# Retimed dispatch layout, vector-engine room, clock-holding matmuls and late relu placement in a step-scheduled AdaLN recurrent and MoE kernel

A Trainium2 kernel in raw Bass, reviewed for correctness before it was run.

## The reference

~~~python
import numpy as np
import jax
import jax.numpy as jnp
def _softmax(x, axis=-1):
    return jax.nn.softmax(x, axis=axis)
def _gelu(x):
    return jax.nn.gelu(x, approximate=True)
def _silu(x):
    return jax.nn.silu(x)
def _sigmoid(x):
    return jax.nn.sigmoid(x)
def _layernorm(x, axis=-1, eps=1e-05):
    m = jnp.mean(x, axis=axis, keepdims=True)
    v = jnp.var(x, axis=axis, keepdims=True)
    return (x - m) / jnp.sqrt(v + eps)
def _scatter_add(tgt, idx, src, axis=0):
    return tgt.at[idx].add(src)
def _segment_sum(src, seg, n):
    return jax.ops.segment_sum(src, seg, n)
kernel_name = 'mk_adaln_d1_jaxref_r8_7c14a1'
def setup_inputs(seed: int=0):
    np.random.seed(seed)
    _w = jnp.asarray
    def _L0_attn_setup():
        import jax, jax.numpy as jnp
        import numpy as np
        DIM, SSM, RNN = (128, 64, 128)
        key = jax.random.key(seed)
        ks = jax.random.split(key, 16)
        s = 0.02
        B, N = (8, 256)
        return {'x': jax.random.normal(ks[0], (B, N, DIM), jnp.float32), 'A': jax.random.normal(ks[1], (SSM, SSM), jnp.float32) * s, 'Bw': jax.random.normal(ks[2], (SSM, DIM), jnp.float32) * s, 'Bb': jnp.zeros((SSM,), jnp.float32), 'Cw': jax.random.normal(ks[3], (DIM, SSM), jnp.float32) * s, 'Cb': jnp.zeros((DIM,), jnp.float32), 'Dw': jax.random.normal(ks[4], (DIM, DIM), jnp.float32) * s, 'Db': jnp.zeros((DIM,), jnp.float32), 'W_ih': jax.random.normal(ks[5], (3 * RNN, DIM), jnp.float32) * s, 'b_ih': jnp.zeros((3 * RNN,), jnp.float32), 'W_hh': jax.random.normal(ks[6], (3 * RNN, RNN), jnp.float32) * s, 'b_hh': jnp.zeros((3 * RNN,), jnp.float32), 'proj_w': jax.random.normal(ks[7], (DIM, RNN), jnp.float32) * s, 'proj_b': jnp.zeros((DIM,), jnp.float32), 'gate_w': jax.random.normal(ks[8], (2, DIM), jnp.float32) * s, 'gate_b': jnp.zeros((2,), jnp.float32)}
    _L0_attn_in = _L0_attn_setup()
    def _L0_ffn_setup():
        import jax, jax.numpy as jnp
        import numpy as np
        B, S, H, E, DFF = (4, 512, 128, 8, 512)
        key = jax.random.key(seed)
        k0, k1, k2, k3 = jax.random.split(key, 4)
        hidden_states = jax.random.normal(k0, (B, S, H), dtype=jnp.float32)
        gate_w = jax.random.normal(k1, (E, H), dtype=jnp.float32) * 0.02
        w1 = jax.random.normal(k2, (E, H, DFF), dtype=jnp.float32) * 0.02
        b1 = jnp.zeros((E, DFF), dtype=jnp.float32)
        w2 = jax.random.normal(k3, (E, DFF, H), dtype=jnp.float32) * 0.02
        b2 = jnp.zeros((E, H), dtype=jnp.float32)
        return {'hidden_states': hidden_states, 'gate_w': gate_w, 'w1': w1, 'b1': b1, 'w2': w2, 'b2': b2}
    _L0_ffn_in = _L0_ffn_setup()
    _L0_c = _w((lambda *s: np.random.randn(*s).astype(np.float32) * 0.05)(8, 128))
    _L0_wmod = _w((lambda *s: np.random.randn(*s).astype(np.float32) * 0.05)(128, 6 * 128) * 128 ** (-0.5))
    _d = {'L0_attn_x': _L0_attn_in['x'], 'L0_attn_A': _L0_attn_in['A'], 'L0_attn_Bw': _L0_attn_in['Bw'], 'L0_attn_Bb': _L0_attn_in['Bb'], 'L0_attn_Cw': _L0_attn_in['Cw'], 'L0_attn_Cb': _L0_attn_in['Cb'], 'L0_attn_Dw': _L0_attn_in['Dw'], 'L0_attn_Db': _L0_attn_in['Db'], 'L0_attn_W_ih': _L0_attn_in['W_ih'], 'L0_attn_b_ih': _L0_attn_in['b_ih'], 'L0_attn_W_hh': _L0_attn_in['W_hh'], 'L0_attn_b_hh': _L0_attn_in['b_hh'], 'L0_attn_proj_w': _L0_attn_in['proj_w'], 'L0_attn_proj_b': _L0_attn_in['proj_b'], 'L0_attn_gate_w': _L0_attn_in['gate_w'], 'L0_attn_gate_b': _L0_attn_in['gate_b'], 'L0_ffn_gate_w': _L0_ffn_in['gate_w'], 'L0_ffn_w1': _L0_ffn_in['w1'], 'L0_ffn_b1': _L0_ffn_in['b1'], 'L0_ffn_w2': _L0_ffn_in['w2'], 'L0_ffn_b2': _L0_ffn_in['b2'], 'L0_c': _L0_c, 'L0_wmod': _L0_wmod}
    _x0 = _d['L0_attn_x']
    _d['L0_attn_x'] = jax.random.normal(jax.random.fold_in(jax.random.key(seed), 1), (8, 512, 128), dtype=_x0.dtype)
    del _x0
    return _d
def reference(L0_attn_x, L0_attn_A, L0_attn_Bw, L0_attn_Bb, L0_attn_Cw, L0_attn_Cb, L0_attn_Dw, L0_attn_Db, L0_attn_W_ih, L0_attn_b_ih, L0_attn_W_hh, L0_attn_b_hh, L0_attn_proj_w, L0_attn_proj_b, L0_attn_gate_w, L0_attn_gate_b, L0_ffn_gate_w, L0_ffn_w1, L0_ffn_b1, L0_ffn_w2, L0_ffn_b2, L0_c, L0_wmod):
    def _L0_attn_ref(x, A, Bw, Bb, Cw, Cb, Dw, Db, W_ih, b_ih, W_hh, b_hh, proj_w, proj_b, gate_w, gate_b):
        import jax, jax.numpy as jnp
        import numpy as np
        DIM, SSM, RNN = (128, 64, 128)
        B, N, D = x.shape
        R = W_hh.shape[1]
        bx = jnp.einsum('bnd,sd->bns', x, Bw) + Bb
        dx = jnp.einsum('bnd,ed->bne', x, Dw) + Db
        gx = jax.nn.sigmoid(jnp.einsum('bnd,gd->bng', x, gate_w) + gate_b)
        ih = jnp.einsum('bnd,rd->bnr', x, W_ih) + b_ih
        bx_t = jnp.swapaxes(bx, 0, 1)
        dx_t = jnp.swapaxes(dx, 0, 1)
        gx_t = jnp.swapaxes(gx, 0, 1)
        ih_t = jnp.swapaxes(ih, 0, 1)
        h_ssm0 = jnp.zeros((B, A.shape[0]), x.dtype)
        h_rnn0 = jnp.zeros((B, R), x.dtype)
        def step(carry, inp):
            h_ssm, h_rnn = carry
            bxt, dxt, gxt, iht = inp
            h_ssm = jax.nn.silu(h_ssm @ A.T + bxt)
            y_ssm = h_ssm @ Cw.T + Cb + dxt
            hh = h_rnn @ W_hh.T + b_hh
            i_r, i_z, i_n = jnp.split(iht, 3, axis=-1)
            h_r, h_z, h_n = jnp.split(hh, 3, axis=-1)
            r = jax.nn.sigmoid(i_r + h_r)
            z = jax.nn.sigmoid(i_z + h_z)
            n = jnp.tanh(i_n + r * h_n)
            h_rnn = (1.0 - z) * n + z * h_rnn
            y_rnn = h_rnn @ proj_w.T + proj_b
            fused = gxt[:, :1] * y_ssm + gxt[:, 1:2] * y_rnn
            return ((h_ssm, h_rnn), fused)
        _, out = jax.lax.scan(step, (h_ssm0, h_rnn0), (bx_t, dx_t, gx_t, ih_t))
        return jnp.swapaxes(out, 0, 1)
    def _L0_ffn_ref(hidden_states, gate_w, w1, b1, w2, b2):
        import jax, jax.numpy as jnp
        import numpy as np
        B, S, H, E, DFF = (4, 512, 128, 8, 512)
        b, s, h = hidden_states.shape
        x = hidden_states.reshape(-1, h)
        gate_logits = x @ gate_w.T
        gate_probs = jax.nn.softmax(gate_logits, axis=-1)
        expert_idx = jnp.argmax(gate_probs, axis=-1)
        expert_w = jnp.take_along_axis(gate_probs, expert_idx[:, None], axis=1)[:, 0]
        out = jnp.zeros_like(x)
        n_experts = w1.shape[0]
        for e in range(n_experts):
            ye = jax.nn.relu(x @ w1[e] + b1[e]) @ w2[e] + b2[e]
            sel = (expert_idx == e)[:, None]
            out = out + jnp.where(sel, ye * expert_w[:, None], 0.0)
        return out.reshape(b, s, h)
    x = L0_attn_x
    mod = (_silu(L0_c) @ L0_wmod).reshape(L0_c.shape[0], 6, 1, -1)
    sa, ca, ga, sb, cb, gb = (mod[:, 0], mod[:, 1], mod[:, 2], mod[:, 3], mod[:, 4], mod[:, 5])
    ga = (2 * (ga >= 0) - 1) * jnp.maximum(jnp.abs(ga), 0.25)
    gb = (2 * (gb >= 0) - 1) * jnp.maximum(jnp.abs(gb), 0.25)
    h = _layernorm(x, axis=-1) * (1 + ca) + sa
    x = x + ga * _L0_attn_ref(h, L0_attn_A, L0_attn_Bw, L0_attn_Bb, L0_attn_Cw, L0_attn_Cb, L0_attn_Dw, L0_attn_Db, L0_attn_W_ih, L0_attn_b_ih, L0_attn_W_hh, L0_attn_b_hh, L0_attn_proj_w, L0_attn_proj_b, L0_attn_gate_w, L0_attn_gate_b)
    h = _layernorm(x, axis=-1) * (1 + cb) + sb
    x = x + gb * _L0_ffn_ref(h, L0_ffn_gate_w, L0_ffn_w1, L0_ffn_b1, L0_ffn_w2, L0_ffn_b2)
    return x
_drawn_inputs = setup_inputs
def setup_inputs(seed=0):
    import zlib
    import numpy as np
    out = dict(_drawn_inputs(seed))
    spreads = {'L0_attn_Bb': (0.0, 0.8),
     'L0_attn_Cb': (0.0, 0.571),
     'L0_attn_Db': (0.0, 0.614),
     'L0_attn_b_ih': (0.0, 0.8),
     'L0_attn_b_hh': (0.0, 0.8),
     'L0_attn_proj_b': (0.0, 0.582),
     'L0_attn_gate_b': (0.0, 0.8),
     'L0_ffn_b1': (0.0, 0.8),
     'L0_ffn_b2': (0.0, 0.8)}
    factors = {'L0_attn_A': 8.0,
     'L0_attn_Bw': 8.0,
     'L0_attn_Cw': 8.0,
     'L0_attn_W_ih': 8.0,
     'L0_attn_W_hh': 8.0,
     'L0_attn_proj_w': 8.0,
     'L0_attn_gate_w': 8.0,
     'L0_ffn_gate_w': 8.0,
     'L0_ffn_w1': 8.0,
     'L0_ffn_w2': 8.0}
    for name, (base, spread) in spreads.items():
        noise = np.random.default_rng([zlib.crc32(name.encode()), seed]).standard_normal(out[name].shape)
        drawn = base * np.exp(spread * noise) if base else spread * noise
        out[name] = jnp.asarray(drawn.astype(out[name].dtype))
    for name, factor in factors.items():
        out[name] = (out[name] * factor).astype(out[name].dtype)
    return out
~~~

## The kernel before

This version passed the check below.

Parts that the change does not touch are left out, as marked.

~~~python
import concourse.bass as bass
from concourse import mybir
from contextlib import ExitStack
F32 = mybir.dt.float32
BF16 = mybir.dt.bfloat16
I32 = mybir.dt.int32
U32 = mybir.dt.uint32
ALU = mybir.AluOpType
ACT = mybir.ActivationFunctionType
AX = mybir.AxisListType
P = 128
B = 8
T = 16
NT = 32
SSM = 64
E = 8
FC = 4
EPS = 1e-5
BANK = 512
COLS = 64
S_WIDE = 128
KB = 3
W_HH, W_IH, W_B, W_DG = 0, 3 * P, 6 * P, 7 * P
W_PROJ = W_DG + P + 2
W_ROUTE = W_PROJ + P
W_MOD = W_ROUTE + E
W_ALL = W_MOD + 6 * P
BI_ALL = 2 * P + 2
CB_N, CB_IH, CB_HH = 0, 2, 5
CB_ALL = 8
C_ID, C_SCORE = 0, P
C_ALL = C_SCORE + E
Y_S, Y_G, Y_R = 0, P, P + 2
SEED_STEPS = 5
WG_R, WG_Z, WG_N, WG_M = 0, P, 2 * P, 3 * P
WG_PARTS = 4
BIAS_STEPS = 9
SIZE = [6, 7, 7, 7, 5]
NG = len(SIZE)
FIRST = [sum(SIZE[:k]) for k in range(NG)]
GMAX = max(SIZE)
SMAX = GMAX + E - 1
SLOT0 = [sum(SIZE[:k]) + k * (E - 1) for k in range(NG + 1)]
NSLOT = SLOT0[NG]
DISPATCH_STEPS = 10
PLACE_STEPS = 5
ROUTE_STEPS = 6
BLOCKS = -(-(E * GMAX + E - 1) // FC) * FC
NBUF = 7
RING = 12
NO = 4
W_EXP = 2 * FC * P + FC + P
ENDED = (2, 2, 0, 0, 0, 0, 0, 0, 0, 1, 1, 0, 0, 0, 1, 0)
NEXT = (0, 0, 0, 0, 0, 0, 0, 1, 1, 0, 0, 1, 1, 1, 0, 0)
ROOM = 2
PICK = ("ABCXD", "BDCAX")
DVE_COST = (270, 215)
DVE_ROOM = (0, 0, 0, 215, 0, 270, 270, 0, 215, 0, 0, 0, 0, 270, 270, 215)
DVE_EARLY = {2: 15, 4: 15, 9: 23, 10: 23}
ACT_ROOM = (1, 1, 1, 1, 2, 1, 2, 1, 1, 1, 2, 2, 1, 1, 2, 2)
def taken(u):
    return (ENDED[u % T] if u >= T else 0) + (NEXT[u % T] if u < (NT - 1) * T else 0)
def group_of_tile(j):
    return max(k for k in range(NG) if FIRST[k] <= j)
FIXED0 = SLOT0[NG - 1]
EXTRA0 = FIXED0 + E
def fixed_expert(n):
    return n - FIXED0 if FIXED0 <= n < EXTRA0 else None
def turn(n):
    return n if n < FIXED0 else n - E
def slot_of_turn(q):
    return q if q < FIXED0 else q + E
def group_of_slot(n):
    return max(k for k in range(NG) if SLOT0[k] <= n)
LEFT_END = (NT + 1) * T + T
def last_tile(k):
    return FIRST[k] + SIZE[k] - 1
def place_at(j, n):
    if j == NT - 1:
        return (j + 2) * T - 1
    if n < 2:
        return (j + 2) * T - 1
    return (j + 2) * T + (n - 2 if j + 2 < NT else 0)
def dispatch_at(k, n):
    at = (last_tile(k) + 2) * T
    return at + (2 + n if at < NT * T else 12 + n // 2)
def scatter_at(j):
    if j == NT - 1:
        return (j + 2) * T - 1
    return (j + 2) * T + (4 if j + 2 < NT else 0)
def rows_at(k):
    return dispatch_at(k, DISPATCH_STEPS - 1) + 1
def order_of_units(k):
    first, end = SLOT0[k], SLOT0[k + 1]
    todo = [("X", first, 0)]
    for n in range(first, end):
        todo += [("A", n, 0), ("A", n, 1)]
        if n > first:
            todo += [("B", n - 1, 0), ("B", n - 1, 1)]
        if k == NG - 1 and n + 1 < end:
            todo += [("X", n + 1, 0)]
        todo += [("C", n, 0), ("C", n, 1)]
        if k < NG - 1 and n + 1 < end:
            todo += [("X", n + 1, 0)]
        todo += [("D", n, 0), ("D", n, 1)]
    return todo + [("B", end - 1, 0), ("B", end - 1, 1)]
def schedule():
    at, on_act, ready, act_ops, dve_used, relu_open = {}, set(), {}, {}, {}, set()
    def may(event, u, place):
        return event in ready and ready[event] <= (u, place)
    def ok(unit, u, place, first):
        kind, n, h = unit
        new = n == first
        if kind == "X":
            return new or may(("C", n - 1, 0), u, place)
        if kind == "A":
            return may(("X", n, 0), u, place) and (new or (may(("C", n - 1, h), u, place) and ("D", n - 1, h) in ready))
        if kind == "C":
            return may(("A", n, h), u, place) and ("A", n, 1) in ready and (new or ("B", n - 1, h) in ready)
        if kind == "D":
            return may(("A", n, h), u, place) and (new or may(("B", n - 1, 1), u, place))
        return may(("C", n, h), u, place) and ("D", n, 1) in ready
    def dve_room(u):
        return 270 if u // T < DVE_EARLY.get(u % T, 0) else DVE_ROOM[u % T]
    def home(unit, u, place):
        kind, n, h = unit
        if kind == "D" or unit[0::2] == ("B", 0):
            return "PE"
        if (kind == "B" or kind != "X" and h) and dve_used.get(u, 0) + DVE_COST[kind == "B"] <= dve_room(u):
            return "DVE"
        if kind != "B" and act_ops.get(u + (place > 0), 0) < ACT_ROOM[(u + (place > 0)) % T]:
            return "ACT"
        return None
    u = 0
    for k in range(NG - 1):
        first, end = SLOT0[k], SLOT0[k + 1]
        head = {"X": [], "A": [], "B": [], "C": [], "D": []}
        for unit in order_of_units(k):
            head[unit[0]].append(unit)
        u = max(rows_at(k) + 4, u)
        while any(head.values()) and u < NT * T:
            place = 0
            while place < ROOM - taken(u):
                for kind in PICK[place > 0]:
                    unit = head[kind][0] if head[kind] else None
                    where = home(unit, u, place) if unit and ok(unit, u, place, first) else None
                    if where:
                        break
                else:
                    break
                head[kind].pop(0)
                at.setdefault(u, []).append(unit)
                ready[unit] = (u, place + 1)
                if where == "ACT":
                    act_ops[u + (place > 0)] = act_ops.get(u + (place > 0), 0) + 1
                    ready[unit] = (u + (place > 0) + 1, 0)
                    if unit[2]:
                        on_act.add(unit)
                if where == "DVE":
                    dve_used[u] = dve_used.get(u, 0) + DVE_COST[kind == "B"]
                    ready[unit] = (u + 1, 1)
                if kind in "AC" and unit[2]:
                    relu_open.update(range(u, ready[unit][0] + ready[unit][1]))
                place += 1
            u += 1
    def room(u):
        return 2 if u < (NT + 1) * T or u > LEFT_END else 3
    u, used = NT * T, 0
    for k in range(NG):
        if k < NG - 1 and rows_at(k) + 4 > u:
            u, used = rows_at(k) + 4, 0
        for i, what in enumerate(order_of_units(k)):
            if what in ready:
                continue
            if i == 1:
                u, used = u + 1, 0
            while used >= room(u):
                u, used = u + 1, 0
            at.setdefault(u, []).append(what)
            used += 1
            if k < NG - 1 and what[0] in "AC" and what[2]:
                on_act.add(what)
    return at, on_act, relu_open
def pre_steps():
    pre, rstd = {}, {}
    for j in range(1, NT):
        at = (j - 1) * T
        steps = (at + 2, at + 3, at + 4, at + 5) if j < 3 else (at - 7, at - 6, at, at + 1)
        for part, u in enumerate(steps):
            pre.setdefault(u, []).append((j, part))
        rstd.setdefault(steps[1], []).append(j)
    return pre, rstd
PRE_AT, RSTD_AT = pre_steps()
UNITS, ON_ACT, RELU_OPEN = schedule()
Y_STEP = {n: u for u, what in UNITS.items() for kind, n, second in what if kind == "B" and second}
Y_AT = {u: n for n, u in Y_STEP.items()}
def final_steps():
    gather, final, u, f = {}, {}, 0, 0
    for k in range(NG):
        done = Y_STEP[SLOT0[k + 1] - 1]
        for i in range(SIZE[k]):
            u = max(u + 1, done + 4)
            if u < NT * T:
                u += min((14 - u) % T, (5 - u) % T if k >= 2 else T)
            if u >= NT * T:
                u = max(u, gather[FIRST[k] + i - 1] + (6 if k < NG - 1 else 3), NT * T + 13)
            gather[FIRST[k] + i] = u
            f = max(f + 1, u + (4 if u < NT * T else 12), NT * T + 18 if u + 4 >= NT * T else 0)
            final[FIRST[k] + i] = f
    return gather, final
GATHER_AT, FINAL_AT = final_steps()
OUT_AT = {j: u + (0 if u + 2 > NT * T else 2 if u % T == 2 else 1) for j, u in FINAL_AT.items()}
TAIL = NT * T + 1
TAIL_X = TAIL + 1
X_STEP = {n: u for u, what in UNITS.items() for kind, n, second in what if kind == "X"}
U_END = max(max(FINAL_AT.values()), max(UNITS)) + 4
def adaln_kernel(nc, x, silu_in, weights, ssm_weights, w1, b1, w2, b2, col_bias, bias_a, bias_b,
                 bias_const, const, out):
    ctx = ExitStack()
    with ctx:
        def sb(name, shape, dt=F32):
            return ctx.enter_context(nc.sbuf_tensor(name, shape, dt))
        def bank(name):
            return ctx.enter_context(nc.psum_tensor(name, [P, 512], F32))
        def sem(name):
            return ctx.enter_context(nc.semaphore(name))
        x_sb = sb("x_sb", [P, NT * P])
        w_sb = sb("w_sb", [P, W_ALL])
        ws_sb = sb("ws_sb", [P, 2 * P])
        w_all = sb("w_all", [P, E, W_EXP])
        wx = sb("wx", [P, NBUF, W_EXP])
        wx1, wx2 = wx[:, :, 0:FC * P], wx[:, :, FC * P:2 * FC * P]
        bx1, bx2 = wx[:, :, 2 * FC * P:2 * FC * P + FC], wx[:, :, 2 * FC * P + FC:W_EXP]
        cb_sb = sb("cb_sb", [P, CB_ALL])
        gate_bias = sb("gate_bias", [P, 3])
        r_seed = sb("r_seed", [P, P])
        n_seed, s_seed = sb("n_seed", [P, P]), sb("s_seed", [P, P])
        const_sb = sb("const_sb", [P, C_ALL])
        ba_sb = sb("ba_sb", [KB, BI_ALL])
        bb_sb = sb("bb_sb", [KB, BI_ALL])
        bc_sb = sb("bc_sb", [KB, KB])
        part_f = sb("part_f", [KB, BI_ALL])
        part_b = sb("part_b", [KB, BI_ALL], BF16)
        bias_bf = sb("bias_bf", [P, BI_ALL], BF16)
        ones_bf = sb("ones_bf", [P, P], BF16)
        ct_sb = sb("ct_sb", [P, B])
        ct_sig = sb("ct_sig", [P, B])
        ct_tok = sb("ct_tok", [P, P])
        mod = sb("mod", [P, 6 * P])
        mod_a = sb("mod_a", [P, 2 * P])
        mod_s = sb("mod_s", [P, 2 * P])
        h_ring = sb("h_ring", [P, 2, T, B])
        wg = sb("wg", [P, 4 * P])
        zeros = sb("zeros", [P, BANK])
        s_ring = sb("s_ring", [P, 2, T, S_WIDE])
        s_hist = sb("s_hist", [P, P])
        r_fac = sb("r_fac", [P, 2, B, 2])
        v_fac = sb("v_fac", [P, 2, B])
        n_fac = sb("n_fac", [P, 2, B])
        mw = sb("mw", [P, 2, B])
        u = sb("u", [P, 2, B])
        eps = sb("eps", [P, 1])
        half = sb("half", [P, 1])
        ve1, ve2 = sb("ve1", [P, 1]), sb("ve2", [P, 1])
        st1 = sb("st1", [P, 6])
        mv1 = sb("mv1", [P, 2])
        rs1 = sb("rs1", [P, 1])
        xc1 = sb("xc1", [P, P])
        h1 = sb("h1", [P, P])
        h1T = sb("h1T", [P, 2, P])
        g_sb = sb("g_sb", [P, 2])
        g_raw = sb("g_raw", [P, 2])
        n_bias = sb("n_bias", [P, 1])
        yr_sb = sb("yr_sb", [P, P])
        mix = sb("mix", [P, P])
        mixg = sb("mixg", [P, P])
        st2 = sb("st2", [P, 6])
        mv2 = sb("mv2", [P, 2])
        rs2 = sb("rs2", [P, 1])
        xc2 = sb("xc2", [P, P])
        h2_ring = sb("h2_ring", [P, RING, P])
        h2T = sb("h2T", [P, 2, P])
        lmax = sb("lmax", [P, 1])
        ld = sb("ld", [P, E])
        sp = sb("sp", [P, E])
        sn = sb("sn", [P, E])
        rn = sb("rn", [P, E])
        ex = sb("ex", [P, E])
        esum = sb("esum", [P, 1])
        prob = sb("prob", [P, NT])
        score = sb("score", [P, E])
        top = sb("top", [P, 1])
        order_i = sb("order_i", [P, P], I32)
        before = sb("before", [P, P], BF16)
        count_i = sb("count_i", [P, 16], I32)
        count = sb("count", [P, 16])
        block_i = sb("block_i", [P, E * GMAX], I32)
        block_row = sb("block_row", [P, E, GMAX])
        ones_e = sb("ones_e", [P, E])
        onehot = sb("onehot", [P, NT, E], BF16)
        row = sb("row", [P, E])
        row_own = sb("row_own", [P, E])
        next_row = sb("next_row", [P, NT, E])
        over = sb("over", [P, E, GMAX])
        n_slots = sb("n_slots", [P, E])
        end_slot = sb("end_slot", [P, E])
        pos_f = sb("pos_f", [P, 1])
        pos = sb("pos", [P, NT], U32)
        passed = sb("passed", [P, SMAX, E])
        ended = sb("ended", [P, SMAX, E])
        expert_f = sb("expert_f", [P, SMAX])
        first_f = sb("first_f", [P, SMAX])
        block_f = sb("block_f", [P, SMAX])
        expert = sb("expert", [P, NG, SMAX], I32)
        place = sb("place", [P, NG, SMAX], I32)
        xs_last = sb("xs_last", [P, NSLOT - FIXED0, P])
        xs_sb = sb("xs_sb", [P, NBUF, P])
# ... lines 318 to 329 left out
        rows = [nc.dram_tensor(f"rows{g}", (BLOCKS * P, P), F32) for g in range(3)]
# ... lines 331 to 372 left out
        def ge(eng, s, n):
            if n > 0:
                eng.wait_ge(s, n)
        def exists(tile):
            return 0 <= tile < NT
        def steps(step):
# ... lines 379 to 405 left out
        def _(eng):
# ... lines 407 to 417 left out
            eng.dma_start(x_sb[:, 2 * P:], x[:, 2 * P:]).then_inc(x_loaded, 16)
            for part, at, n in ((w1, 0, FC * P), (w2, FC * P, FC * P), (b1, 2 * FC * P, FC), (b2, 2 * FC * P + FC, P)):
                eng.dma_start(w_all[:, :, at:at + n],
                              part[:, :].rearrange("p (e n) -> p e n", e=E)).then_inc(w_all_loaded, 16)
            eng.wait_ge(zeros_set, 1)
# ... lines 423 to 428 left out
            def load_expert(n):
# ... lines 430 to 437 left out
                eng.dma_start(wx[:, b:b + 1, :], w_all[:, bass.ds(e, 1), :]).then_inc(wx_loaded[b], 16)
                if s == 0 and k < NG - 1:
                    eng.wait_ge(scattered[k % 3], 16 * sum(SIZE[i] for i in range(k % 3, k + 1, 3)))
                at = block_of[n] = eng.value_load(place[0:1, k, s:s + 1], min_val=0, max_val=BLOCKS - 1)
                if n >= EXTRA0:
                    eng.dma_start(xs_last[:, n - FIXED0:n - FIXED0 + 1, :],
                                  blocks(k)[:, bass.ds(at, 1), :]).then_inc(last_loaded[n - FIXED0], 16)
                    return
                eng.dma_start(xs_sb[:, b:b + 1, :], blocks(k)[:, bass.ds(at, 1), :]).then_inc(xs_loaded[b], 16)
            def load_fixed(n):
                k = NG - 1
                if n == FIXED0:
                    eng.wait_ge(scattered[k % 3], 16 * sum(SIZE[i] for i in range(k % 3, k + 1, 3)))
                at = fixed_expert(n) * GMAX
                eng.dma_start(xs_last[:, n - FIXED0:n - FIXED0 + 1, :],
                              blocks(k)[:, at:at + 1, :]).then_inc(last_loaded[n - FIXED0], 16)
            def store_y(n):
                k, b = group_of_slot(n), n % NBUF
                ge(eng, y_ready, n + 1)
                at = block_of.pop(n) if fixed_expert(n) is None else fixed_expert(n) * GMAX
                eng.dma_start(blocks(k)[:, bass.ds(at, 1), :], y_sb[:, b:b + 1, :]).then_inc(y_stored[b], 16)
            load_at = {}
            for n in range(NSLOT):
                if fixed_expert(n) is not None:
                    continue
                at, q = rows_at(group_of_slot(n)), turn(n)
                if q >= NBUF:
                    at = max(at, Y_STEP[slot_of_turn(q - NBUF)] + 1)
                load_at.setdefault(at, []).append(n)
            def step(u, c, q, t):
                if t == 0 and c in (2, 6):
# ... lines 469 to 485 left out
        def _(eng):
# ... lines 487 to 524 left out
            eng.wait_ge(w_loaded, 48)
            for at, src, columns, by in ((WG_R, W_HH, 2 * P, 0.5), (WG_N, W_HH + 2 * P, P, 0.25), (WG_M, W_HH, P, -0.25)):
                nc.gpsimd.tensor_scalar(wg[:, at:at + columns], w_sb[:, src:src + columns], by, None,
                                        ALU.mult).then_inc(wg_scaled, 1)
            nc.gpsimd.tensor_scalar(w_sb[:, W_PROJ:W_PROJ + P], w_sb[:, W_PROJ:W_PROJ + P], 0.5, None,
                                    ALU.mult).then_inc(wg_scaled, 1)
            def step(u, c, q, t):
                for tile in RSTD_AT.get(u, []):
                    rstd(tile, mv1, ve1, rs1, ln1_step, ve1_done, rs1_ready)
                if t == 7 and exists(c - 1):
                    rstd(c - 1, mv2, ve2, rs2, ln2_step, ve2_done, rs2_ready)
                for j in range(NT):
# ... lines 537 to 544 left out
        def _(eng):
# ... lines 546 to 589 left out
            def step(g, c, q, t):
                pq, pt = (q, t - 1) if t else (1 - q, T - 1)
                k = t % 2
                if exists(c):
                    ge(eng, r_ready, g + 1)
                    nc.scalar.activation(r_fac[:, k, :, 1], r_cols(q, t), ACT.Tanh, scale=0.5).then_inc(rn_ready, 1)
                if 0 < g <= NT * T:
                    ge(eng, s_ready, g)
                    nc.scalar.activation(s_ring[0:SSM, pq, pt, 0:B], s_cols(g - 1), ACT.Silu).then_inc(hs_ready, 1)
                if exists(c):
                    ge(eng, z_ready, g + 1)
                    nc.scalar.activation(v_fac[:, k, :], z_cols(q, t), ACT.Tanh, scale=-0.5).then_inc(sig_ready, 1)
                    ge(eng, pre_n_ready, g + 1)
                    nc.scalar.activation(n_fac[:, k, :], n_pairs(q, t)[:, :, 1], ACT.Tanh).then_inc(tanh_ready, 1)
                j, w = c - 1, work_step(c, t)
                if exists(j):
                    if t == 2:
                        ge(eng, y_filled, j + 1)
# ... lines 608 to 613 left out
                for place, (kind, n, second) in enumerate(UNITS.get(g - 1, [])):
                    if place > 0 and leaves_by_act(kind, n, second):
                        leave_psum(kind, n, second)
                if exists(j):
                    if t == 0:
                        ge(eng, hs_ready, c * T)
# ... lines 620 to 624 left out
                    if w == 12:
                        exponentials(j)
                if exists(c + 1):
                    if t == 1:
                        seed_nh(1 - q)
# ... lines 630 to 665 left out
        def _(eng):
# ... lines 667 to 744 left out
            def bias_part(n):
# ... lines 746 to 749 left out
                eng.wait_ge(bias_step, n)
                k, what = divmod(n - 1, 3)
                mask = bc_sb[:, k:k + 1]
                if what == 0:
                    nc.vector.tensor_copy(part_b[:, :], part_f[:, :]).then_inc(bias_step, 1)
                if what == 1 and k == 0:
                    nc.vector.tensor_scalar(bias_bf[0:KB, :], part_b[:, :], mask, None, ALU.mult).then_inc(bias_step, 1)
                if what == 1 and k > 0:
                    nc.vector.scalar_tensor_tensor(out=bias_bf[0:KB, :], in0=part_b[:, :], scalar=mask,
                                                   in1=bias_bf[0:KB, :], op0=ALU.mult, op1=ALU.add).then_inc(bias_step, 1)
                if what == 2:
                    nc.vector.tensor_tensor(part_f[:, :], part_f[:, :], part_b[:, :],
                                            ALU.subtract).then_inc(bias_step, 1)
# ... lines 763 to 822 left out
            def lay_out(k, n):
                fixed = 1 if k == NG - 1 else 0
                m, s = SIZE[k], SIZE[k] - 1 if fixed else SIZE[k] + E - 1
                ge(eng, placed, PLACE_STEPS * (last_tile(k) + 1))
# ... lines 827 to 856 left out
            def step(g, c, q, t):
# ... lines 858 to 862 left out
                k = t % 2
                if exists(c):
                    ge(eng, rn_ready, 2 * g + 2)
                    pairs = nz_bank[q][:, 2 * t * B:2 * (t + 1) * B]
                    nc.vector.tensor_tensor_scan(pairs, r_fac[:, k, :, :].rearrange("p b k -> p (b k)"), pairs,
                                                 0.0, ALU.mult, ALU.add).then_inc(pre_n_ready, 1)
                if exists(c):
                    ge(eng, sig_ready, g + 1)
                    nc.vector.scalar_tensor_tensor(out=mw[:, k, :], in0=v_fac[:, k, :], scalar=1.0,
# ... lines 872 to 879 left out
                j, w = c - 1, work_step(c, t)
                if exists(j):
                    xs = x_sb[:, j * P:(j + 1) * P]
                    if t == 2:
# ... lines 884 to 915 left out
                for i in range(NT):
                    for n in range(PLACE_STEPS):
                        if g == place_at(i, n):
                            place_rows(i, n)
                for i in range(NG):
                    for n in range(DISPATCH_STEPS):
                        if g == dispatch_at(i, n):
# ... lines 923 to 925 left out
                for kind, n, second in UNITS.get(g, []):
                    if second and kind in "AC" and (kind, n, second) not in ON_ACT:
                        h = kind == "C"
                        ge(eng, w1b_ready, 2 * n + h + 1)
# ... lines 930 to 951 left out
        def _(eng):
# ... lines 953 to 1004 left out
                    eng.wait_ge(wg_scaled, WG_PARTS)
                ge(eng, uw_ready, 2 * g - 1)
                mm(r_cols(q, t), wg[:, WG_M:WG_M + P], mw[:, (g - 1) % 2, :], start=False, stop=True, skip_group_check=True)
            def count_of(kinds, u, place):
                return sum(kind in kinds and second
                           for at, what in UNITS.items() if at <= u
                           for i, (kind, n, second) in enumerate(what) if at < u or i < place)
            def hold_clock(u, place, width):
                ge(eng, relu_b_ready, count_of("AC", u, place))
                mm(hid_bank[1][:, 0:width], ident, w_sb[:, W_MOD:W_MOD + width], start=True, stop=True)
            def unit(kind, n, second):
                h = kind in "CB"
                at = (2 * h + second) * P
                e, b = fixed_expert(n), None if fixed_expert(n) is not None else turn(n) % NBUF
                if kind == "X":
                    if n < FIXED0:
                        eng.wait_ge(xs_loaded[b], 16 * (n // NBUF + 1))
                    else:
                        eng.wait_ge(last_loaded[n - FIXED0], 16)
                    if X_STEP[n] < TAIL_X:
                        ge(eng, relu_a_ready, 2 * n)
                    else:
                        ge(eng, h_ready, NT * T)
                    transpose(rows_bank(n), xs_sb[:, b, :] if n < FIXED0 else xs_last[:, n - FIXED0, :]).then_inc(x_filled, 1)
                    return
                if kind in "AC":
                    if kind == "A" and not second:
                        if b is not None:
                            eng.wait_ge(wx_loaded[b], 16 * (turn(n) // NBUF + 1))
                        ge(eng, xT_ready, n + 1)
                    ge(eng, (relu_a_ready, relu_b_ready)[second], 2 * n + h)
                    mm(hid_bank[second][:, 0:P], w_all[:, e, at:at + P] if b is None else wx1[:, b, at:at + P],
                       xT[:, n % 2, :],
                       start=True, stop=True).then_inc((w1a_ready, w1b_ready)[second], 1)
                    return
                if kind == "D" and not second:
                    ge(eng, y_ready, n)
                ge(eng, (relu_a_ready, relu_b_ready)[second], 2 * n + h + 1)
                last = mm(y_bank[:, 0:P], (hid_a, hid_b)[second][:, h, :],
                          w_all[:, e, FC * P + at:FC * P + at + P] if b is None else wx2[:, b, at:at + P],
                          start=kind == "D" and not second, stop=kind == "B" and second > 0)
                if second:
                    last.then_inc(w2_done, 1)
            def repeated(columns):
                return columns.unsqueeze(1).to_broadcast([P, P // E, E])
            def tile_work(c, q, t, g):
                j = c - 1
                if exists(j):
                    jq = 1 - q
                    if t == 0:
                        ge(eng, ld_ready, j)
                        ge(eng, placed, PLACE_STEPS * (j - 1) + 2)
                        mm(work[:, 0:2 * P + 2], ones_tok, bias_bf[:, :],
                           start=True, stop=False)
                        mm(work[:, 0:P + 2], h1T[:, jq, :], w_sb[:, W_DG:W_DG + P + 2], start=False, stop=False)
                    if t == 1:
                        ge(eng, h_ready, c * T)
                        mm(work[:, Y_R:Y_R + P], h_ring[:, jq, :, :].rearrange("p t b -> p (t b)"), w_sb[:, W_PROJ:W_PROJ + P],
                           start=False, stop=False)
                        ge(eng, s_hist_ready, c)
                        mm(work[:, Y_S:Y_S + P], s_hist[:, :], ws_sb[:, P:2 * P],
                           start=False, stop=True).then_inc(y_filled, 1)
                    if t == 9:
                        ge(eng, h2_ready, j + 1)
                        if exists(c + 1):
                            ge(eng, n_seeded, 2 * c + 4)
                        transpose(work[:, 0:P], h2_ring[:, j % RING, :]).then_inc(h2T_filled, 1)
                    if t == 10:
                        ge(eng, h2T_ready, j + 1)
                        mm(work[:, 0:P], h2T[:, jq, :], repeated(w_sb[:, W_ROUTE:W_ROUTE + E]),
                           start=True, stop=True).then_inc(logits_filled, 1)
                    if t == (13 if j == NT - 1 else 14):
                        ge(eng, onehot_ready, c)
                        if exists(c + 1):
                            ge(eng, z_seeded, c + 2)
                        if c == 1:
                            eng.wait_ge(tables_set, 4)
                        mm(work[:, 0:P], before[:, :], repeated(onehot[:, j, :]),
                           start=True, stop=True, skip_group_check=True)
                        mm(work[:, P:2 * P], ones_bf[:, :], repeated(onehot[:, j, :]),
                           start=False, stop=True, skip_group_check=True).then_inc(rank_filled, 1)
                if exists(c + 1):
                    if t == 7:
                        ge(eng, mix_ready, c)
                        pre(c + 1, 1 - q, 0)
                    if t == 8:
                        pre(c + 1, 1 - q, 1)
                    if t == 11:
                        pre(c + 1, 1 - q, 2)
                    if t == 12:
                        pre(c + 1, 1 - q, 4)
                    if t == 13:
                        ge(eng, ld_ready, c)
                        pre(c + 1, 1 - q, 3)
            def step(g, c, q, t):
                if g == T:
                    eng.wait_ge(bias_step, BIAS_STEPS)
                    eng.wait_ge(ones_set, 1)
                    eng.wait_ge(ring_cleared, 5)
                pq, pt = (q, t - 1) if t else (1 - q, T - 1)
                if exists(c):
                    k = (t - 1) % 2
                    ge(eng, uw_ready, 2 * g)
                    mm(r_cols(q, t), wg[:, WG_R:WG_R + P] if g else w_sb[:, W_HH:W_HH + P], u[:, k, :],
                       start=False, stop=True, skip_group_check=True).then_inc(r_ready, 1)
                    ge(eng, h_ready, g)
                    if g == 0:
                        ge(eng, n_seeded, 2)
                    if t == 14 and exists(c + 1):
                        ge(eng, z_seeded, c + 2)
                    mm(n_pairs(q, t), wg[:, WG_N:WG_N + P] if g else w_sb[:, W_HH + 2 * P:W_HH + 3 * P],
                       h_ring[:, pq, pt, :].unsqueeze(2).to_broadcast([P, B, 2]),
                       start=False, stop=True, skip_group_check=True).then_inc(rn_ready, 1)
                    if g == 0:
                        ge(eng, z_seeded, 1)
                    if t == 2 and exists(c + 1):
                        ge(eng, n_seeded, 2 * c + 3)
                    if t == 9 and exists(c + 1):
                        ge(eng, n_seeded, 2 * c + 4)
                    mm(z_cols(q, t), wg[:, WG_Z:WG_Z + P] if g else w_sb[:, W_HH + P:W_HH + 2 * P], h_ring[:, pq, pt, :],
                       start=False, stop=True, skip_group_check=True).then_inc(z_ready, 1)
                w = work_step(c, t)
                if w != 9:
                    tile_work(c, q, w, g)
                units = UNITS.get(g, [])
                for kind, n, second in units:
                    if kind == "X" and n == FIXED0:
                        for _ in range(2):
                            hold_clock(g, 0, 2 * P)
                    unit(kind, n, second)
                if w == 9:
                    tile_work(c, q, w, g)
                if exists(c):
                    room = 0 if g in RELU_OPEN else ROOM - taken(g) - len(units)
                    if room == 2:
                        hold_clock(g, len(units), 2 * P)
                    if room == 1:
                        hold_clock(g, len(units), P)
                    if g == 0:
                        ge(eng, rn_ready, 2)
                    ge(eng, hs_ready, g)
                    state_space(g, pq, pt).then_inc(s_ready, 1)
                    if exists((g + 1) // T):
                        carried(g + 1)
            steps(step)
def kernel(**inputs):
    import numpy as np
    import concourse.bacc as bacc
    from concourse.bass_utils import run_bass_kernel_spmd
    a = {k.removeprefix("L0_"): np.asarray(v) for k, v in inputs.items()}
    f32 = np.float32
    def zeros(*shape):
        return np.zeros(shape, f32)
    x = a["attn_x"].reshape(B, NT, T, P).transpose(2, 0, 1, 3).reshape(P, NT * P)
    bw = zeros(P, P)
    bw[:, 0:SSM] = a["attn_Bw"].T
    weights = np.concatenate([a["attn_W_hh"].T, a["attn_W_ih"].T, bw, a["attn_Dw"].T, a["attn_gate_w"].T,
                              a["attn_proj_w"].T, a["ffn_gate_w"].T, a["wmod"]], axis=1)
    ssm_weights = np.concatenate([a["attn_A"].T, a["attn_Cw"].T], axis=1)
    w1 = a["ffn_w1"].transpose(1, 0, 2).reshape(P, E * FC * P)
    w2 = a["ffn_w2"].reshape(E, FC, P, P).transpose(2, 0, 1, 3).reshape(P, E * FC * P)
    b1 = a["ffn_b1"].reshape(E * FC, P).T
    bb = zeros(P)
    bb[0:SSM] = a["attn_Bb"]
    b_ih, b_hh = a["attn_b_ih"].reshape(3, P), a["attn_b_hh"].reshape(3, P)
    col_bias = np.stack([b_hh[2], b_ih[2], b_ih[0], b_ih[1], bb, b_hh[0], b_hh[1], zeros(P)], axis=1)
    def rows(*parts):
        return np.tile(np.concatenate(parts), (KB, 1))
    bias_a = rows(a["attn_Cb"], a["attn_gate_b"], a["attn_proj_b"])
    bias_b = rows(a["attn_Db"], zeros(2), zeros(P))
    part_mask = np.eye(KB, dtype=f32)
    const = zeros(P, C_ALL)
    const[:, C_ID:C_ID + P] = np.eye(P, dtype=f32)
    const[:, C_SCORE:C_SCORE + E] = np.arange(E, 0, -1, dtype=f32)
    arrays = dict(x=x, silu_in=a["c"].T, weights=weights, ssm_weights=ssm_weights, w1=w1, b1=b1, w2=w2, b2=np.tile(a["ffn_b2"].reshape(-1), (P, 1)),
                  col_bias=col_bias, bias_a=bias_a, bias_b=bias_b, bias_const=part_mask, const=const)
    nc = bacc.Bacc("TRN2", target_bir_lowering=False, num_devices=1)
    feeds, args = {}, []
    for name, array in arrays.items():
        array = np.ascontiguousarray(array)
        feeds[f"in_{name}"] = array
        args.append(nc.dram_tensor(f"in_{name}", array.shape, mybir.dt.from_np(array.dtype),
                                   kind="ExternalInput").ap())
    args.append(nc.dram_tensor("out_0", (P, NT * P), F32, kind="ExternalOutput").ap())
    adaln_kernel(nc, *args)
    r = run_bass_kernel_spmd(nc, [feeds], core_ids=[0])
    o = np.asarray(r.results[0]["out_0"]).reshape(T, B, NT, P)
    return np.ascontiguousarray(o.transpose(1, 2, 0, 3).reshape(B, NT * T, P))
~~~

## The change

The change smooths the vector engine's load within each 16-step tile period. The ten steps that lay out an expert group get an explicit table, `LAY_OUT`, which puts them where the vector engine has time instead of in ten consecutive steps, and the early allowance at offset 9 is dropped to match. On the tensor engine the clock-holding matmuls now run before the transpose of the second layernorm's output, so they fill the time in which that input is awaited. Late second-half relus of the earlier groups move from ScalarE to VectorE once the recurrence has ended.

~~~diff
--- before.py
+++ after.py
@@ -55,9 +55,9 @@
 ROOM = 2
 PICK = ("ABCXD", "BDCAX")
 DVE_COST = (270, 215)
 DVE_ROOM = (0, 0, 0, 215, 0, 270, 270, 0, 215, 0, 0, 0, 0, 270, 270, 215)
-DVE_EARLY = {2: 15, 4: 15, 9: 23, 10: 23}
+DVE_EARLY = {2: 15, 4: 15, 10: 23}
 ACT_ROOM = (1, 1, 1, 1, 2, 1, 2, 1, 1, 1, 2, 2, 1, 1, 2, 2)
 def taken(u):
     return (ENDED[u % T] if u >= T else 0) + (NEXT[u % T] if u < (NT - 1) * T else 0)
 def group_of_tile(j):
@@ -80,11 +80,12 @@
         return (j + 2) * T - 1
     if n < 2:
         return (j + 2) * T - 1
     return (j + 2) * T + (n - 2 if j + 2 < NT else 0)
+LAY_OUT = (0, 1, 1, 2, 6, 10, 10, 11, 12, 12)
 def dispatch_at(k, n):
     at = (last_tile(k) + 2) * T
-    return at + (2 + n if at < NT * T else 12 + n // 2)
+    return at + (LAY_OUT[n] if at < NT * T else 12 + n // 2)
 def scatter_at(j):
     if j == NT - 1:
         return (j + 2) * T - 1
     return (j + 2) * T + (4 if j + 2 < NT else 0)
@@ -177,9 +178,9 @@
             while used >= room(u):
                 u, used = u + 1, 0
             at.setdefault(u, []).append(what)
             used += 1
-            if k < NG - 1 and what[0] in "AC" and what[2]:
+            if k < NG - 1 and u < (NT + 1) * T and what[0] in "AC" and what[2]:
                 on_act.add(what)
     return at, on_act, relu_open
 def pre_steps():
     pre, rstd = {}, {}
@@ -1131,16 +1132,17 @@
                     if kind == "X" and n == FIXED0:
                         for _ in range(2):
                             hold_clock(g, 0, 2 * P)
                     unit(kind, n, second)
-                if w == 9:
-                    tile_work(c, q, w, g)
                 if exists(c):
                     room = 0 if g in RELU_OPEN else ROOM - taken(g) - len(units)
                     if room == 2:
                         hold_clock(g, len(units), 2 * P)
                     if room == 1:
                         hold_clock(g, len(units), P)
+                if w == 9:
+                    tile_work(c, q, w, g)
+                if exists(c):
                     if g == 0:
                         ge(eng, rn_ready, 2)
                     ge(eng, hs_ready, g)
                     state_space(g, pq, pt).then_inc(s_ready, 1)
~~~

## The check

The check is the build for the chip, then a run in the instruction-level simulator with its race detector on. The run must end, and the outputs must be finite and agree with the reference within bounds. The ways it can end:

A. it passes
B. a data race: two accesses to the same memory (SBUF, PSUM or DRAM) that nothing orders, a PSUM bank conflict among them
C. a semaphore race: a wait that different increments can meet, or an increment or clear that is not ordered with a wait and can change what the wait sees
D. deadlock or hang: instructions wait on each other for ever, whether the build finds the cycle, the simulator stops, or the run times out
E. NaN or inf turns up in an output or on the way
F. wrong values: finite, but they differ from the reference by more than the check allows
G. a read of memory that was never written or still holds another tile's data, or an access out of bounds
H. the build refuses the kernel: no space, an operand or instruction that the hardware rules do not allow, or a check of the builder such as low-precision accumulation
I. the chip stops the program with an error

## The review, before the run

**1. `LAY_OUT` against the `placed` semaphore (least trust).** `place_rows` and `lay_out` are both traced in the vector engine's block. In each step the place loop comes first, then the dispatch loop.

`lay_out(k, n)` opens, for every `n`, with `ge(eng, placed, PLACE_STEPS * (last_tile(k) + 1))`. It therefore demands all five place steps of the group's last tile. The diff does not touch that line.

The place steps of tile j, for j + 2 < NT, fall as follows:
- n = 0, 1 at `(j + 2) * T - 1`
- n = 2, 3, 4 at `(j + 2) * T + (n - 2)`, which is offsets 0, 1, 2

Before the change, layout step 0 stood at `at + 2`. Place step 4 is traced at the same offset and ahead of it, so the wait was met by instructions already issued.

After the change, `LAY_OUT[0]` is 0 and `LAY_OUT[1]` and `LAY_OUT[2]` are 1. Group 0 with real numbers:
- `SIZE[0] = 6`, so `last_tile(0) = 5` and `at = 7 * 16 = 112`.
- `dispatch_at(0, 0) = 112`, and the wait is `placed >= 30`.
- `place_at(5, 2) = 112`, `place_at(5, 3) = 113`, `place_at(5, 4) = 114`.
- With one increment per place step, five full tiles plus three steps give 28 when the wait is reached.

The missing two increments come from instructions later in the same vector stream. The Trainium skill's PSUM page calls the VectorE queue strict FIFO, so they can never issue.

One increment per step is supported by TensorE's `ge(eng, placed, PLACE_STEPS * (j - 1) + 2)`. It asks for full earlier tiles plus the two steps placed at `(j + 1) * T - 1`. `place_rows` itself is not shown, but for the wait to be met, all remaining increments would have to come from step 2 alone.

The data may well be ready. If `next_row` is final after the first two place steps, starting layout at offset 0 is sensible, but the threshold would have to drop to about `PLACE_STEPS * last_tile(k) + 2`. Groups 0 to 3 all use the table and share the fault. Group 4 has `at = 528`, keeps `12 + n // 2`, and is unaffected.

Once VectorE stops at g = 112, `pre_n_ready` and `uw_ready` stop rising. ScalarE and TensorE then block on them, and the run cannot end.

**2. Layout order.** The table never decreases and the loop visits n in ascending order, so layout steps stay in order. `rows_at` moves from `at + 12` to `at + 13`, and loads and unit starts are derived from it.

**3. `hold_clock` before `tile_work` at w = 9.** It writes `hid_bank[1]`, while the transpose writes `work`. It waits for `count_of("AC", u, place)` second-half relus. `RELU_OPEN` excludes steps in which such a relu is still open. At g before 112 no expert units exist, so nothing new is waited for. Safe.

**4. The `on_act` condition.** From u >= (NT + 1) * T, second-half A and C relus of earlier groups go to VectorE. VectorE's loop handles units with `(kind, n, second) not in ON_ACT`, and already did so for group 4. `relu_b_ready` thresholds depend on n and h, not on the engine. This lies long after the stall.

**5. `DVE_EARLY`.** Dropping offset 9 falls back to `DVE_ROOM[9] = 0`. Units only move, and leftovers are taken by the final loop of `schedule()`.

**6. Shapes, dtypes, numerics, space.** No buffer changes, the waits are kept, and the relus that move to VectorE use its existing `ALU.add`, `ALU.max` form, so a new uninitialised read, bounds issue or rounding is unlikely.

The stall at g = 112 comes before any expert unit, so a later race or wrong value has no chance to show first.

Chances: A 4%, B 1%, C 1%, D 91%, E 0%, F 1%, G 1%, H 1%, I 0%.

Forecast: D.

## The result

The version deadlocked.

~~~text
DeadlockException: Deadlock detected!
simulate(): machine quiescent with 59 timeline(s) still parked — deadlock:
  core 0 I-17018: parked on DeviceAcquire { device: Engine { engine: PE, component: WAIT_STAGE }, role: OTHER, parts: DeviceParts { mask: 65535, mode: 0 } }
  core 0 I-17018: parked on SemWait { wait: SyncWait { sync_type: semaphore, id: 125, ant_name: Some("uw_ready"), wait_mode: sem_ge_imm, wait_value: Some(227), wait_reg: None }, receive_overhead_ns: 29 }
  core 0 I-17019: parked on DeviceAcquire { device: Engine { engine: PE, component: WAIT_STAGE }, role: OTHER, parts: DeviceParts { mask: 65535, mode: 0 } }
  core 0 I-17021: parked on DeviceAcquire { device: Engine { engine: PE, component: WAIT_STAGE }, role: OTHER, parts: DeviceParts { mask: 65535, mode: 0 } }
  core 0 I-17022: parked on DeviceAcquire { device: Engine { engine: PE, component: WAIT_STAGE }, role: OTHER, parts: DeviceParts { mask: 65535, mode: 0 } }
  core 0 I-17024: parked on DeviceAcquire { device: Engine { engine: PE, component: WAIT_STAGE }, role: OTHER, parts: DeviceParts { mask: 65535, mode: 0 } }
  core 0 I-17025: parked on DeviceAcquire { device: Engine { engine: PE, component: WAIT_STAGE }, role: OTHER, parts: DeviceParts { mask: 65535, mode: 0 } }
  core 0 I-17027: parked on DeviceAcquire { device: Engine { engine: PE, component: WAIT_STAGE }, role: OTHER, parts: DeviceParts { mask: 65535, mode: 0 } }
  core 0 I-17028: parked on DeviceAcquire { device: Engine { engine: PE, component: WAIT_STAGE }, role: OTHER, parts: DeviceParts { mask: 65535, mode: 0 } }
  core 0 I-17029: parked on DeviceAcquire { device: Engine { engine: PE, component: ISSUE_QUEUE }, role: OTHER, parts: DeviceParts { mask: 65535, mode: 0 } }
  core 0 I-2264: parked on SemWait { wait: SyncWait { sync_type: semaphore, id: 141, ant_name: Some("h_ready"), wait_mode: sem_ge_imm, wait_value: Some(116), wait_reg: None }, receive_overhead_ns: 8 }
  core 0 I-4106: parked on SemWait { wait: SyncWait { sync_type: semaphore, id: 138, ant_name: Some("pre_n_ready"), wait_mode: sem_ge_imm, wait_value: Some(114), wait_reg: None }, receive_overhead_ns: 8 }
  core 0 I-4107: parked on DeviceAcquire { device: Engine { engine: Activation, component: WAIT_STAGE }, role: OTHER, parts: DeviceParts { mask: 65535, mode: 0 } }
  core 0 I-4109: parked on DeviceAcquire { device: Engine { engine: Activation, component: WAIT_STAGE }, role: OTHER, parts: DeviceParts { mask: 65535, mode: 0 } }
[cut]
~~~

## The repair

A later version passed the same check. Against the failing version:

~~~diff
--- before.py
+++ after.py
@@ -75,19 +75,19 @@
 LEFT_END = (NT + 1) * T + T
 def last_tile(k):
     return FIRST[k] + SIZE[k] - 1
 def place_at(j, n):
     if j == NT - 1:
         return (j + 2) * T - 1
     if n < 2:
         return (j + 2) * T - 1
     return (j + 2) * T + (n - 2 if j + 2 < NT else 0)
-LAY_OUT = (0, 1, 1, 2, 6, 10, 10, 11, 12, 12)
+LAY_OUT = (6, 6, 9, 10, 10, 10, 11, 11, 12, 12)
 def dispatch_at(k, n):
     at = (last_tile(k) + 2) * T
     return at + (LAY_OUT[n] if at < NT * T else 12 + n // 2)
 def scatter_at(j):
     if j == NT - 1:
         return (j + 2) * T - 1
     return (j + 2) * T + (4 if j + 2 < NT else 0)
 def rows_at(k):
     return dispatch_at(k, DISPATCH_STEPS - 1) + 1
~~~

## Why

**Code order.** Both sides of the deadlock are in the vector engine's own stream. In each step of its `step`, the loop that calls `place_rows` comes before the loop over `dispatch_at`. Every call of `lay_out(k, n)` opens with `ge(eng, placed, PLACE_STEPS * (last_tile(k) + 1))`.

For group 0, `SIZE[0]` is 6, so `last_tile(0)` is 5 and the wait is `placed >= 30`. The order for tile 5 is:

- g = 111: place steps 0 and 1, by `(j + 2) * T - 1`.
- g = 112: place step 2, then layout step 0, because `LAY_OUT[0]` is 0. This is the waiter.
- g = 113 and g = 114: place steps 3 and 4. These are the holders.

Tile 4 finished placing at g = 98 and tile 6 starts at g = 127. At one increment per place step, `placed` is 5 * 5 + 3 = 28 at the wait. The missing two increments belong to instructions that stand later in the same in-order stream, so the wait can never be met.

**The message.** The printed parks place the stop between the recurrence of step 112 and the scan of step 113.

- PE is parked on `uw_ready` at 227. The odd form `2 * g - 1` gives g = 114, the `carried(g + 1)` call at the end of step 113. PE has therefore passed `ge(eng, uw_ready, 2 * g)` at 226 and `ge(eng, h_ready, g)` at 113, so the recurrence results of step 112 had arrived.
- A wait on `pre_n_ready` at 114 is parked. `ge(eng, pre_n_ready, g + 1)` gives g = 113, so the scan of step 113 has not run.
- That scan's own wait, `rn_ready` at 2 * 113 + 2 = 228, was fed. ScalarE issues the `r_fac` activation before its wait on `pre_n_ready`, and PE issues the n matmul before `carried`. The scan was not held by its inputs; VectorE had stopped earlier.

**The repair.** It changes one line, `LAY_OUT = (6, 6, 9, 10, 10, 10, 11, 11, 12, 12)`. The first layout step of group 0 moves to g = 118, after place step 4 at g = 114, so `placed` is 30 when the wait is reached. The same holds for groups 1 to 3, which use the same table. Group 4 has `at` = 33 * 16 = 528 and never used it.

The wait itself is unchanged, so the repair cures the order and does not loosen a guard. The last entry is still 12, so `rows_at` stays at `at + 13`.

The other edits of the failing change remain in the passing version: the shorter `DVE_EARLY`, the `hold_clock` matmuls ahead of `tile_work`, and the `on_act` condition. They were not the cause.

By the arithmetic, any table whose entries are all at least 2 would meet the wait, since place step 4 is traced first at that offset. The repair's values from 6 upward go further than this fault requires.

**Not settled.** The printed message is cut, and no park on `placed` is visible in it. The body of `place_rows` is left out, so one increment per step, issued by VectorE itself, is inferred from `PLACE_STEPS`, from the waits and from the block in which it is called. The park on `h_ready` at 116 matches no printed wait that can be counted out. Whether `lay_out` really needs place steps 3 and 4, so that a lower threshold could have been right, is not shown.

## On a chip

Yes: the chip would hang as well, because the increments that VectorE waits for come from later instructions of its own queue. This rests on the code's order, on the Trainium skill's "PSUM — Partial Sum Buffer" page, which calls the VectorE queue strict FIFO, and on its "Debugging Trainium Hangs" page, which lists unsatisfiable semaphore waits as a cause of hangs. No run on a chip is shown.

## The review in hindsight

The review named the fault and the outcome. The deciding step was to put `place_at(5, n)` and `dispatch_at(0, 0)` on one time axis and count `placed`: "five full tiles plus three steps give 28 when the wait is reached", against a wait of 30. It also read the trace order inside one step, which explains why the old offset of 2 worked.

The forecast that `pre_n_ready` and `uw_ready` would stop rising and hold ScalarE and TensorE matches the printed parks. It said openly that `place_rows` was not shown, and supported one increment per step from TensorE's wait `PLACE_STEPS * (j - 1) + 2`.

One gap is worth naming. For the moved `hold_clock`, the argument "At g before 112 no expert units exist, so nothing new is waited for" covers only the steps before the stall. "Safe" for the later steps was argued only through `RELU_OPEN` and the separate banks, without counting `relu_b_ready`. The passing repair keeps that edit, so nothing came of it.

## What to carry to other kernels

When a table that sets the time of work on an in-order engine is changed, list every semaphore that the moved work waits on and find where its increments are issued. If the same engine issues them, they must stand earlier in its stream, including the order of the loops inside one step. Count the value at the first trip that uses the new table: here 28 against 30 showed the deadlock without a run.
